# A change to a kernel

A Trainium2 kernel in Tile. Each change is traced through the code before it is run; then its result is given, and at the end why.

## The inputs

From the reference program:

~~~python
kernel_name = 'mk_pixart_resid_d2_seqx_r8_7837e1'
~~~

The reference program's inputs, by name, type and shape:

~~~text
x: float32 [16, 128, 128]
cond_1024: float32 [16, 128]
ctx_1024: float32 [16, 77, 128]
L0_xcond_attn1_wq: float32 [128, 1024]
L0_xcond_attn1_wk: float32 [128, 1024]
L0_xcond_attn1_wv: float32 [128, 1024]
L0_xcond_attn1_wo: float32 [1024, 128]
L0_xcond_attn1_bo: float32 [128]
L0_xcond_attn2_wq: float32 [128, 1024]
L0_xcond_attn2_wk: float32 [128, 1024]
L0_xcond_attn2_wv: float32 [128, 1024]
L0_xcond_attn2_wo: float32 [1024, 128]
L0_xcond_attn2_bo: float32 [128]
L0_xcond_ff_w1: float32 [128, 1024]
L0_xcond_ff_b1: float32 [1024]
L0_xcond_ff_w2: float32 [512, 128]
L0_xcond_ff_b2: float32 [128]
L0_xcond_norm1_w: float32 [128, 256]
L0_xcond_norm1_b: float32 [256]
L0_xcond_norm2_w: float32 [128, 256]
L0_xcond_norm2_b: float32 [256]
L0_xcond_norm3_w: float32 [128, 256]
L0_xcond_norm3_b: float32 [256]
L0_ffn_sg: float32 [352, 128]
L0_ffn_su: float32 [352, 128]
L0_ffn_sd: float32 [128, 352]
L0_ffn_rg: float32 [7, 352, 128]
L0_ffn_ru: float32 [7, 352, 128]
L0_ffn_rd: float32 [7, 128, 352]
L0_ffn_wr: float32 [7, 128]
L0_ffn_rb: float32 [7]
L1_xcond_q_mu: float32 [1, 1, 128]
L1_xcond_q_logsig: float32 [1, 1, 128]
L1_xcond_lnkv_g: float32 [128]
L1_xcond_lnkv_b: float32 [128]
L1_xcond_lnq_g: float32 [128]
L1_xcond_lnq_b: float32 [128]
L1_xcond_lnm_g: float32 [128]
L1_xcond_lnm_b: float32 [128]
L1_xcond_lnp_g: float32 [128]
L1_xcond_lnp_b: float32 [128]
L1_xcond_wk: float32 [128, 128]
L1_xcond_bk: float32 [128]
L1_xcond_wv: float32 [128, 128]
L1_xcond_bv: float32 [128]
L1_xcond_wq: float32 [128, 128]
L1_xcond_bq: float32 [128]
L1_xcond_wu: float32 [128, 128]
L1_xcond_bu: float32 [128]
L1_xcond_w1: float32 [128, 128]
L1_xcond_b1: float32 [128]
L1_xcond_w2: float32 [128, 128]
L1_xcond_b2: float32 [128]
L1_ffn_w_gate: float32 [128, 8]
L1_ffn_b_gate: float32 [8]
L1_ffn_W1: float32 [8, 128, 512]
L1_ffn_b1: float32 [8, 512]
L1_ffn_W2: float32 [8, 512, 128]
L1_ffn_b2: float32 [8, 128]
~~~

## The kernel

This version passes the check below. Parts that the changes do not touch are left out, as marked.

~~~python
import math
from contextlib import ExitStack
import concourse.bass as bass
import concourse.tile as tile
from concourse import mybir
from concourse._compat import with_exitstack
from concourse.ap import dram_disjoint_views
from concourse.masks import make_identity
F32 = mybir.dt.float32
I32 = mybir.dt.int32
AF = mybir.ActivationFunctionType
ALU = mybir.AluOpType
AX = mybir.AxisListType
PSUM = bass.MemoryType.PSUM
P = 128
B = 16
D = 128
NC = 77
H = 16
DH = 64
EX0 = 8
I0 = 352
EX1 = 8
M1 = 512
# ... lines 25 to 31 stand in the diff
    return (pairs + ne * (P - 1)) // P
C_NORM = 0
C_FFB1 = 6
C_LNKV, C_LNQ, C_LNM = 14, 16, 18
C_BK, C_BV, C_BQ, C_B1S = 20, 21, 22, 23
N_COLS = 24
(R_BO1, R_BO2, R_FFB2, R_QMU, R_QLS, R_LNPG, R_LNPB, R_BU, R_B2S) = range(9)
R_COND = 9
# ... lines 40 to 42 left out
def pixart_kernel(
    ctx: ExitStack,
# ... lines 45 to 50 left out
    rows: bass.AP,
    norm_w: bass.AP,
    attn_w: bass.AP,
    glu_w: bass.AP,
    moe0_w: bass.AP,
    slot_w: bass.AP,
    moe1_w: bass.AP,
    gate_w: bass.AP,
    out: bass.AP,
):
    nc = tc.nc
    V, S, G, PE = nc.vector, nc.scalar, nc.gpsimd, nc.tensor
    const = ctx.enter_context(tc.tile_pool(name="const", bufs=1))
# ... lines 64 to 107 stand in the diff
    def scratch(nm, nt):
        z = dram.tile([nt * P, D], F32, name=f"sorted_z{nm}")
        y = dram.tile([nt * P, D], F32, name=f"sorted_y{nm}")
        for j in range(0, nt, 4):
            n = min(4, nt - j)
            dma(out=z[j * P : (j + n) * P, :].rearrange("(k p) d -> p k d", p=P), in_=zero_sb[:, :n, :])
        return z, y
    ident = const.tile([P, P], F32, name="ident")
    make_identity(nc, ident)
    def col(i, p=P):
        return cols_sb[:p, i : i + 1]
# ... lines 119 to 125 stand in the diff
        V.tensor_scalar(ada_sh[:, k, :], pe[:, 1, :], col(C_NORM + 2 * k + 1), None, ALU.add)
    mhalf = const.tile([P, 4], F32, name="mhalf")
    G.memset(mhalf, -0.5)
    def small(nm, tag, p, n, lane):
        return sm.tile([P, 4], F32, name=f"{tag}{nm}", tag=f"{tag}{lane}", bufs=6 if lane == "" else 2)[:p, :n]
    def rsqrt(v, p, n, nm, lane):
        y = small(nm, "y", p, n, lane)
        G.tensor_tensor(y, v, mhalf[:p, :n], ALU.pow)
        return y
    def ln_stats(src, p, n, nm, lane=""):
        st = sm.tile([P, 4, 6], F32, name=f"st{nm}", tag=f"st{lane}", bufs=6 if lane == "" else 2)[:p, :n, :]
        for i in range(n):
            V.bn_stats(st[:, i, :], src[:, i, :])
        me, qe, mo, qo = (st[:, :, k] for k in (1, 2, 4, 5))
        dm, mean, q = (small(nm, k, p, n, lane) for k in ("dm", "mv", "qq"))
        V.tensor_tensor(dm, me, mo, ALU.subtract)
        V.scalar_tensor_tensor(q, qe, D * LN_EPS, qo, ALU.add, ALU.add)
        V.scalar_tensor_tensor(dm, dm, 0.25, dm, ALU.mult, ALU.mult)
        V.scalar_tensor_tensor(q, q, 1.0 / D, dm, ALU.mult, ALU.add)
        rs = rsqrt(q, p, n, nm, lane)
        V.tensor_tensor(mean, me, mo, ALU.add)
        V.tensor_scalar(mean, mean, 0.5, None, ALU.mult)
        return rs, mean
    def normalize(dst, src, rs, mean, n):
        for i in range(n):
# ... lines 151 to 158 stand in the diff
        normalize(dst, src, rs, mean, k)
        for i in range(k, n):
# ... lines 161 to 168 stand in the diff
    def row_add(ap, k, n):
# ... lines 170 to 277 stand in the diff
            V.tensor_scalar(
# ... lines 279 to 287 stand in the diff
            for c in range(n):
                PE.matmul(
# ... lines 290 to 339 stand in the diff
                ps[j] = wide(f"glu{g}_{c}_{j}")
# ... lines 341 to 349 stand in the diff
        m = small(nm, "m", P, 4, lane)
        V.tensor_reduce(m, lg, AX.X, ALU.max)
        V.tensor_tensor(oh, lg, m.unsqueeze(2).to_broadcast([P, 4, ne]), ALU.is_equal)
        desc = srow[:, 23 - ne : 23].unsqueeze(1).to_broadcast([P, 4, ne])
        V.tensor_tensor(oh, oh, desc, ALU.mult)
        f = small(nm, "f", P, 4, lane)
        V.tensor_reduce(f, oh, AX.X, ALU.max)
# ... lines 357 to 368 stand in the diff
        out=before, in_=before, compare_op=ALU.is_gt, fill=0.0, base=0, pattern=[[1, P]], channel_multiplier=-1
    )
    ones = rt.tile([P, P], F32, name="ones")
    G.memset(ones, 1.0)
    NTM = n_tiles(2 * PARTS[0][1] * P, EX0 - 1)
    tile0 = rt.tile([P, NTM], F32, name="tile0")
    G.iota(tile0, pattern=[[P, NTM]], base=0, channel_multiplier=0, allow_small_or_imprecise_dtypes=True)
    w_issue = []
    class Routed:
        def __init__(self, kind, part, ne, nk, w, w0):
            self.nm = nm = f"{kind}{part}_"
            self.part, self.ne, self.nk, self.w, self.w0 = part, ne, nk, w, w0
            self.b0, self.nb = PARTS[part]
# ... lines 382 to 388 stand in the diff
            self.wk = self.tile([P, nk, nb], "wk")
            V.memset(self.any[:, nb, :], 0.0)
            V.memset(self.cum[:, 0, :], 0.0)
        def tile(self, shape, tag, dt=F32):
            return rt.tile(shape, dt, name=f"{tag}{self.nm}", tag=f"{tag}{self.part}")
        def group(self, i):
            return slice(4 * i, 4 * i + 4)
        def normed(self, i, nm):
            g = self.b0 // 4 + i
            rg = r[:, 4 * g : 4 * g + 4, :]
# ... lines 399 to 405 stand in the diff
        def count(self, i):
            for b in range(4 * i, 4 * i + 4):
# ... lines 408 to 414 stand in the diff
            V.tensor_scalar(ci, pr[:, nb, :], float(P - 1), None, ALU.add)
            V.tensor_scalar(ci, ci, 7, 7, ALU.logical_shift_right, ALU.logical_shift_left)
            sc = [rt.tile([P, 16], F32, name=f"sc{nm}{k}", tag=f"sc{k}") for k in range(4)]
            for t in sc:
                V.memset(t[:, :8], 0.0)
            V.tensor_copy(sc[0][:, 8 : 8 + ne], ci)
            for k in range(3):
                V.tensor_tensor(
                    sc[k + 1][:, 8 : 8 + ne], sc[k][:, 8 : 8 + ne], sc[k][:, 8 - (1 << k) : 8 + ne - (1 << k)], ALU.add
                )
            ends, starts = sc[3][:, 8 : 8 + ne], sc[3][:, 7 : 7 + ne]
            past = rt.tile([P, NTM, 8], F32, name=f"past{nm}", tag="past")[:1, :nt, :ne]
            V.tensor_tensor(
                past, tile0[:1, :nt].unsqueeze(2).to_broadcast([1, nt, ne]),
                ends[:1].unsqueeze(1).to_broadcast([1, nt, ne]), ALU.is_ge,
            )
            te = rt.tile([1, NTM], F32, name=f"te{nm}", tag="te")[:, :nt]
# ... lines 432 to 435 left out
            at = rt.tile([P, nb, ne], F32, name=f"at{nm}", tag="at")
# ... lines 437 to 440 left out
            self.slot = self.tile([P, nk * nb], "slot", I32)
            V.tensor_copy(self.slot, sl.rearrange("p k b -> p (k b)"))
            self.ws = []
        def weights(self):
# ... lines 445 to 448 left out
            with tc.issue_after(w_issue[-1]) if w_issue else ExitStack():
# ... lines 450 to 452 left out
                w_issue.append(dma(out=w[:, : self.w.shape[1]], in_=self.w[bass.ds(row, P), :]).ins)
            self.ws.append(w)
        def scatter(self):
            for _ in range(WBUFS - 1):
                self.weights()
            nb = self.nb
            views = dram_disjoint_views(self.sz, self.nk * nb)
            for n in range(self.nk * nb):
                G.indirect_dma_start(
                    out=views[n], out_offset=bass.IndirectOffsetOnAxis(ap=self.slot[:, n : n + 1], axis=0),
                    in_=self.z[:, n % nb, :], in_offset=None,
                )
        def tiles(self, up, down):
            nt, zs, zT, acts = self.nt, {}, {}, {}
# ... lines 467 to 473 stand in the diff
                    )
                PE.transpose(t, zs[0][:, j % 4, :], ident)
                zT[j] = ph.tile([P, P], F32, name=f"zTn{self.nm}{j}", tag="zTn", bufs=3)
                S.copy(zT[j], t)
            def finish(j):
                y = psX.tile([P, D], F32, name=f"yn{self.nm}{j}", tag="x")
                ys = ph.tile([P, D], F32, name=f"ys{self.nm}{j}", tag="ysn", bufs=4)
                down(self.ws[j], acts[j], y, ys)
                self.weights()
                nc.scalar.dma_start(out=self.sy[j * P : (j + 1) * P, :], in_=ys)
            turn(0, psX.tile([P, P], F32, name=f"tn{self.nm}", tag="x"))
# ... lines 485 to 494 left out
        def combine(self, i):
            for b in range(4 * i, 4 * i + 4):
                for k in range(self.nk):
                    yb = ph.tile([P, D], F32, name=f"yg{self.nm}{b}_{k}", tag="ygn", bufs=4)
                    n = k * self.nb + b
                    G.indirect_dma_start(
                        out=yb, out_offset=None, in_=self.sy,
                        in_offset=bass.IndirectOffsetOnAxis(ap=self.slot[:, n : n + 1], axis=0),
                    )
                    rb = r[:, self.b0 + b, :]
                    V.scalar_tensor_tensor(rb, yb, self.wk[:, k, b : b + 1], rb, ALU.mult, ALU.add)
    def moe0_route(R, i):
        nm, gs, g = f"{R.nm}{i}", R.group(i), R.b0 // 4 + i
        zT = R.normed(i, nm)
        ne = EX0 - 1
        lg = router(g, zT, 0, ne, 0, nm)
        m1 = one_hot_max(lg, ne, f"a{nm}", R.oh[:, 0, gs, :], g)
# ... lines 512 to 518 left out
        V.tensor_tensor(th, m1, m2, ALU.subtract)
        S.activation(th, th, AF.Tanh, scale=0.5)
        V.tensor_scalar(R.wk[:, 0, gs], th, 0.5, 0.5, ALU.mult, ALU.add)
        V.tensor_scalar(R.wk[:, 1, gs], th, -0.5, 0.5, ALU.mult, ALU.add)
        return zT
    def silu_gate(a, gate, up, nm, n):
        th = ph.tile([P, 512], F32, name=f"th{nm}", tag="gate")[:, :n]
        S.activation(th, gate, AF.Tanh, scale=0.5)
        gs = ph.tile([P, 512], F32, name=f"gs{nm}", tag="gate2")[:, :n]
        V.scalar_tensor_tensor(gs, th, 1.0, gate, ALU.add, ALU.mult)
# ... lines 529 to 543 stand in the diff
        ps = []
        for j in range(2):
            ps.append(wide(f"gu{nm}_{j}"))
            for c in range(3):
                k = j * IP + c * P
# ... lines 549 to 555 stand in the diff
        for c in range(3):
            PE.matmul(
                y, lhsT=a[:, c * P : (c + 1) * P], rhs=w[:, 2 * IP + c * D : 2 * IP + (c + 1) * D],
                start=(c == 0), stop=(c == 2),
            )
        S.copy(ys, y)
# ... lines 562 to 588 stand in the diff
            vu[:, b0 : b0 + 4, 0:D], pu[:NC], brow[:NC, R_BU, :].unsqueeze(1).to_broadcast([NC, 4, D]), ALU.add
# ... lines 590 to 598 stand in the diff
        rs, mean = ln_stats(rg, P, 4, f"n{g}", g)
        normalize(sl, rg, rs, mean, 4)
        V.tensor_tensor(sl, sl, eqs.unsqueeze(1).to_broadcast([P, 4, D]), ALU.mult)
# ... lines 602 to 628 stand in the diff
                pl[:, i, :], lhsT=skT[:, b * NC : (b + 1) * NC], rhs=qT[:, i * P : (i + 1) * P], start=True, stop=True
            )
        mx = small(nm, "smx", NC, 4, g)
        V.tensor_reduce(mx, pl, AX.X, ALU.max)
        e = work(g, f"se{nm}", [P, 4, P])[:NC]
        V.tensor_tensor(e, pl, mx.unsqueeze(2).to_broadcast([NC, 4, P]), ALU.subtract)
        S.activation(e, e, AF.Exp, scale=SC)
        ri = small(nm, "sri", NC, 4, g)
        V.tensor_reduce(ri, e, AX.X, ALU.add)
        V.reciprocal(ri, ri)
        for i in range(4):
            G.tensor_scalar(e[:, i, :], e[:, i, :], ri[:, i : i + 1], 1e-8, ALU.mult, ALU.add)
        return e
# ... lines 642 to 648 stand in the diff
            ri = small(f"{nm}_{h}", "sru", P, 2, g)
            V.reciprocal(ri, pu[:, :, D])
            for i in range(2):
                sl = slots[:, b0 + 2 * h + i, :]
                V.scalar_tensor_tensor(sl, pu[:, i, 0:D], ri[:, i : i + 1], sl, ALU.mult, ALU.add)
    def slot_mlp_in(it, g):
        return slot_norm_t(g, f"m{it}_{g}", C_LNM)
# ... lines 656 to 672 stand in the diff
        rs, mean = ln_stats(sl, P, 4, f"p{it}_{g}", g)
        normalize_on(sl, sl, rs, mean, 4, 0, f"p{it}_{g}", g)
        for k, op in ((R_LNPG, ALU.mult), (R_LNPB, ALU.add)):
            V.tensor_tensor(sl, sl, brow[:, k, :].unsqueeze(1).to_broadcast([P, 4, D]), op)
    def moe1_route(R, i):
        nm, gs, g = f"{R.nm}{i}", R.group(i), R.b0 // 4 + i
        zT = R.normed(i, nm)
        lg = router(g, zT, 7, EX1, 7, nm)
        m = one_hot_max(lg, EX1, nm, R.oh[:, 0, gs, :], g)
        V.tensor_copy(R.any[:, gs, :], R.oh[:, 0, gs, :])
        R.count(i)
        ex = sm.tile([P, 4, 8], F32, name=f"ex{nm}", tag=f"lg2{g}", bufs=1)
        V.tensor_tensor(ex, lg, m.unsqueeze(2).to_broadcast([P, 4, EX1]), ALU.subtract)
        S.activation(ex, ex, AF.Exp)
        pm = R.wk[:, 0, gs]
        V.tensor_reduce(pm, ex, AX.X, ALU.add)
        V.reciprocal(pm, pm)
    def moe1_up(w, zT, nm):
        acts = []
        for j in range(2):
            ps = wide(f"h1{nm}_{j}")
            spare = ps[:, 3 * P :]
# ... lines 695 to 701 stand in the diff
                    S.activation(a[:, c, :], src, AF.Relu, bias=w[:, b1 : b1 + 1])
                else:
                    V.tensor_scalar(a[:, c, :], src, w[:, b1 : b1 + 1], 0.0, ALU.add, ALU.max)
                acts.append(a[:, c, :])
            if j == 0:
                yield spare
        yield acts
    def moe1_down(w, a, y, ys):
# ... lines 710 to 716 stand in the diff
        gs = range(b0 // 4, (b0 + nb) // 4)
        for g in gs:
            slot_init(g)
        for it in range(T_SLOTS):
            qs = {g: slot_query(it, g) for g in gs}
            es = {g: slot_attend(it, g, qs[g]) for g in gs}
            hs = {}
            for g in gs:
                slot_update(it, g, es[g])
                hs[g] = slot_mlp_in(it, g)
            for g in gs:
                slot_mlp(it, g, hs[g])
            for g in gs:
                slot_close(it, g)
# ... lines 731 to 740 stand in the diff
        R.scatter()
        return z
# ... lines 743 to 765 stand in the diff
    for p in range(2):
        for i in range(PARTS[p][1] // 4):
            m1[p].combine(i)
            b0 = PARTS[p][0] + 4 * i
            dma(out=outr[:, b0 : b0 + 4, :], in_=r[:, b0 : b0 + 4, :])
def _layout(a):
    import numpy as np
    cat = np.concatenate
    def chunks(w):
        return cat(np.split(w, w.shape[0] // P, axis=0), axis=1)
# ... lines 776 to 782 left out
    rows = cat(
# ... lines 784 to 800 left out
        for w1, w2, b1, b2 in zip(*[a["L1_ffn_" + n] for n in ("W1", "W2", "b1", "b2")])
# ... lines 802 to 817 left out
def kernel(**inputs):
# ... lines 819 to 825 left out
    for name, v in _layout({k: _np.asarray(v) for k, v in inputs.items()}).items():
        v = _np.ascontiguousarray(v)
        arrays[f"in_{name}_dram"] = v
        args.append(nc.dram_tensor(f"in_{name}_dram", v.shape, _mybir.dt.from_np(v.dtype), kind="ExternalInput").ap())
    args.append(nc.dram_tensor("out_0_dram", (B, P, D), _mybir.dt.float32, kind="ExternalOutput").ap())
# ... lines 831 to 834 left out
~~~

## The check

Each version is built for the chip and then run in the instruction-level simulator with its race detector on. The run must end, and the outputs must be finite and agree with the reference within bounds. A version can fail by a data race, a semaphore race, a deadlock, NaN or inf, wrong values, a read of memory that it has not written, or a refusal by the build. The simulator fills memory that was never written with NaN and refuses most reads of bytes that still belong to an earlier tile. Tile gives a tile its slot at its first write; tiles of one tag take their slots in the order in which the code first writes them, while other ready work may be reordered; a deadlock over slots is found when the kernel is built.

## Change 1, to the kernel above

~~~diff
--- before.py
+++ after.py
@@ -25,7 +25,7 @@
 T_SLOTS = 3
 LN_EPS = 1e-5
 PARTS = ((0, 12), (12, 4))
-WBUFS = 6
+WBUFS = 4
 WT = 1156
 IP = 384
 def n_tiles(pairs, ne):
@@ -64,44 +64,59 @@
     sm = ctx.enter_context(tc.tile_pool(name="sm", bufs=6))
     zp = ctx.enter_context(tc.tile_pool(name="zp", bufs=2))
     att_ctx = ExitStack()
-    psS = att_ctx.enter_context(tc.tile_pool(name="psS", bufs=2, space=PSUM))
-    psT = att_ctx.enter_context(tc.tile_pool(name="psT", bufs=2, space=PSUM))
-    psM = att_ctx.enter_context(tc.tile_pool(name="psM", bufs=2, space=PSUM))
-    x0 = const.tile([P, B, D], F32, name="x0")
     r = const.tile([P, B, D], F32, name="r")
     cols_sb = const.tile([P, N_COLS], F32, name="cols_sb")
     condT = const.tile([P, B], F32, name="condT")
-    attc = att_ctx.enter_context(tc.tile_pool(name="attc", bufs=1))
-    normw = attc.tile([P, 6, D], F32, name="normw")
-    ctxT = attc.tile([P, B * NC], F32, name="ctxT")
     brow = const.tile([P, 9, D], F32, name="brow")
     srow = const.tile([P, 23], F32, name="srow")
     gluw = const.tile([P, 12, D], F32, name="gluw")
     slotw = const.tile([P, 6, D], F32, name="slotw")
     gatew = const.tile([P, 15], F32, name="gatew")
     wsh = const.tile([P, 3 * IP], F32, name="wsh")
+    ccond = const.tile([B, D], F32, name="ccond")
     xr = x.rearrange("b s d -> s b d")
     dma = nc.sync.dma_start
-    wpool = att_ctx.enter_context(tc.tile_pool(name="w", bufs=4))
-    def load_w(src, n, name):
-        t = wpool.tile([P, n], F32, name=name, tag="w")
-        dma(out=t, in_=src)
-        return t
-    dma(out=x0[:, 0:2, :], in_=xr[:, 0:2, :])
+    class Attention:
+        def __init__(self, part, es, ring):
+            self.part, self.ring = part, ring
+            self.b0, self.nb = PARTS[part]
+            self.sb = es.enter_context(tc.tile_pool(name=f"att{part}", bufs=ring, reuse_waits="tile"))
+            px, tag = (self.sb, "x0") if part == 0 else (zp, "x")
+            self.x = px.tile([P, self.nb, D], F32, name=f"x{part}", tag=tag, bufs=part + 1)
+            self.ctxT = self.sb.tile([P, self.nb * NC], F32, name=f"ctxT{part}", bufs=1)
+            self.w = []
+        def load_x(self, b, n):
+            b0 = self.b0 + b
+            dma(out=self.x[:, b : b + n, :], in_=xr[:, b0 : b0 + n, :])
+        def load_ctx(self):
+            dma(out=self.ctxT, in_=ctx_feat[:, self.b0 * NC : (self.b0 + self.nb) * NC])
+        def load_w(self, k):
+            t = self.sb.tile([P, 2048], F32, name=f"wa{self.part}_{k}", tag=f"w{k % 2}")
+            dma(out=t, in_=attn_w[k])
+            self.w.append(t)
+    att = Attention(0, att_ctx, 2)
+    normw = att.sb.tile([P, 6, D], F32, name="normw", bufs=1)
+    att.load_x(0, 2)
     dma(out=cols_sb, in_=cols)
     dma(out=condT, in_=cond_t)
     dma(out=normw, in_=norm_w.rearrange("p (k d) -> p k d", d=D))
-    w_att = [load_w(attn_w[0], 2048, "wa0"), load_w(attn_w[1], 2048, "wa1")]
+    att.load_w(0)
+    att.load_w(1)
     dma(out=brow, in_=rows[0, 0 : 9 * D].partition_broadcast(P).rearrange("p (k d) -> p k d", d=D))
     dma(out=srow, in_=rows[0, R_SMALL * D : N_ROWS].partition_broadcast(P))
-    for b in range(2, B, 2):
-        dma(out=x0[:, b : b + 2, :], in_=xr[:, b : b + 2, :])
-    dma(out=ctxT, in_=ctx_feat)
-    w_att += [load_w(attn_w[2], 2048, "wa2"), load_w(attn_w[3], 2048, "wa3")]
+    for b in range(2, PARTS[0][1], 2):
+        att.load_x(b, 2)
+    att.load_ctx()
+    att.load_w(2)
+    att.load_w(3)
     dma(out=gluw, in_=glu_w.rearrange("p (k d) -> p k d", d=D))
     dma(out=gatew, in_=gate_w)
     dma(out=wsh, in_=moe0_w[0:P, :])
     dma(out=slotw, in_=slot_w.rearrange("p (k d) -> p k d", d=D))
+    dma(out=ccond, in_=rows[0, R_COND * D : (R_COND + B) * D].rearrange("(b d) -> b d", d=D))
+    att.psS = att_ctx.enter_context(tc.tile_pool(name="psS", bufs=2, space=PSUM))
+    att.psT = att_ctx.enter_context(tc.tile_pool(name="psT", bufs=2, space=PSUM))
+    att.psM = att_ctx.enter_context(tc.tile_pool(name="psM", bufs=2, space=PSUM))
     dram = ctx.enter_context(tc.tile_pool(name="dram", bufs=1, space=bass.MemoryType.DRAM))
     zero_sb = zp.tile([P, 4, D], F32, name="zero_sb", tag="z")
     G.memset(zero_sb, 0.0)
@@ -119,7 +134,7 @@
     ada_sc = const.tile([P, 3, B], F32, name="ada_sc")
     ada_sh = const.tile([P, 3, B], F32, name="ada_sh")
     for k in range(3):
-        pe = psM.tile([P, 2, B], F32, name=f"ada{k}", tag="mm")
+        pe = att.psM.tile([P, 2, B], F32, name=f"ada{k}", tag="mm")
         for j in range(2):
             PE.matmul(pe[:, j, :], lhsT=normw[:, 2 * k + j, :], rhs=condT, start=True, stop=True)
         V.tensor_scalar(ada_sc[:, k, :], pe[:, 0, :], col(C_NORM + 2 * k), 1.0, ALU.add, ALU.add)
@@ -151,8 +166,6 @@
             V.tensor_scalar(
                 dst[:, i, :], src[:, i, :], mean[:, i : i + 1], rs[:, i : i + 1], ALU.subtract, ALU.mult
             )
-    def t_tag(g):
-        return "t"
     def normalize_on(dst, src, rs, mean, n, k, nm, lane):
         nmr = small(nm, "nmr", P, n - k, lane)
         V.scalar_tensor_tensor(nmr, mean[:, k:n], -1.0, rs[:, k:n], ALU.mult, ALU.mult)
@@ -161,8 +174,7 @@
             S.activation(
                 dst[:, i, :], src[:, i, :], AF.Identity, bias=nmr[:, i - k : i - k + 1], scale=rs[:, i : i + 1]
             )
-    def transpose_n(z, p, n, nm, g=0):
-        t = psT.tile([P, 4, P], F32, name=f"t{nm}", tag=t_tag(g))
+    def transpose_n(z, p, n, t):
         for i in range(n):
             PE.transpose(t[:, i, :p], z[:, i, :], ident[:p, :p])
         return t
@@ -170,108 +182,152 @@
         G.tensor_tensor(ap, ap, brow[:, k, :].unsqueeze(1).to_broadcast([P, n, D]), ALU.add)
     GB = 2
     GT = GB * P
-    def attn_prologue(g, ap_):
-        ph, gi = divmod(g, B // GB)
-        b0 = gi * GB
+    def attn_query_key(A, ph, gi):
+        b0 = A.b0 + gi * GB
+        nm = f"{A.part}_{ph}_{gi}"
         rg = r[:, b0 : b0 + GB, :]
-        z = zp.tile([P, 4, D], F32, name=f"za{g}", tag="z")
+        z = zp.tile([P, 4, D], F32, name=f"za{nm}", tag="z")[:, :GB, :]
         if ph == 0:
-            xg = x0[:, b0 : b0 + GB, :]
-            rs, mean = ln_stats(xg, P, GB, f"i{g}")
+            xg = A.x[:, gi * GB : gi * GB + GB, :]
+            rs, mean = ln_stats(xg, P, GB, f"i{nm}", A.lane)
             normalize(rg, xg, rs, mean, GB)
-        rs, mean = ln_stats(rg, P, GB, f"j{g}")
+        rs, mean = ln_stats(rg, P, GB, f"j{nm}", A.lane)
         normalize(z, rg, rs, mean, GB)
         row_add(rg, R_BO1 if ph == 0 else R_BO2, GB)
-        t = transpose_n(z, P, GB, f"a{g}")
-        hT = zp.tile([P, 512], F32, name=f"ha{g}", tag="h")
+        t = transpose_n(z, P, GB, A.bank("t", [P, 4, P], f"ta{nm}"))
+        hT = zp.tile([P, 512], F32, name=f"ha{nm}", tag="h")[:, :GT]
         for i in range(GB):
             b = b0 + i
             S.activation(
                 hT[:, i * P : (i + 1) * P], t[:, i, :], AF.Identity,
                 bias=ada_sh[:, ph, b : b + 1], scale=ada_sc[:, ph, b : b + 1],
             )
-        hT = hT[:, :GT]
         nk = P if ph == 0 else NC
-        kvT = hT if ph == 0 else ctxT[:, b0 * NC : (b0 + GB) * NC]
-        wqk, wvo = w_att[2 * ph], w_att[2 * ph + 1]
-        qT = ap_.tile([P, 8, GT], F32, name=f"q{g}", tag="q")
-        kT = ap_.tile([P, 8, GT], F32, name=f"k{g}", tag="k")
-        v = ap_.tile([P, GB, H, DH], F32, name=f"v{g}", tag="v")
+        kvT = hT if ph == 0 else A.ctxT[:, gi * GB * NC : (gi + 1) * GB * NC]
+        wqk, wvo = A.w[2 * ph], A.w[2 * ph + 1]
+        qT = A.sb.tile([P, 8, GT], F32, name=f"q{nm}", tag="q")
+        kT = A.sb.tile([P, 8, GT], F32, name=f"k{nm}", tag="k")
         for dst, src, w0, n in ((qT, hT, 0, GT), (kT, kvT, 1024, GB * nk)):
             for c in range(0, 8, 2):
-                pq = psM.tile([P, 2, 256], F32, name=f"pq{g}_{w0}_{c}", tag="mm")
+                pq = A.bank("mm", [P, 2, 256], f"pq{nm}_{w0}_{c}")
                 for j in range(2):
                     w = w0 + (c + j) * P
                     PE.matmul(pq[:, j, :n], lhsT=wqk[:, w : w + P], rhs=src, start=True, stop=True)
                 S.copy(dst[:, c : c + 2, :n], pq[:, :, :n])
-        for i in range(GB):
-            for hh in range(2):
-                pv = psM.tile([P, 8, DH], F32, name=f"pv{g}_{i}_{hh}", tag="mm")
-                PE.matmul(
-                    pv[:nk].rearrange("p h d -> p (h d)"), lhsT=kvT[:, i * nk : (i + 1) * nk],
-                    rhs=wvo[:, hh * 512 : (hh + 1) * 512], start=True, stop=True,
-                )
-                S.copy(v[:nk, i, hh * 8 : (hh + 1) * 8, :], pv[:nk])
-        return dict(ph=ph, b0=b0, nk=nk, qT=qT, kT=kT, v=v, wo=wvo, g=g)
-    def scores(st, i, hg, ap_):
-        nk, nm = st["nk"], f"{st['g']}_{i}_{hg}"
-        ps = psS.tile([P, 2, 512], F32, name=f"s{nm}", tag="s")
+        return dict(b0=b0, nk=nk, qT=qT, kT=kT, kvT=kvT, w=wvo, nm=nm)
+    def attn_value(A, st, i):
+        nk, nm = st["nk"], f"{st['nm']}_{i}"
+        st["v", i] = v = A.sb.tile([P, H, DH], F32, name=f"v{nm}", tag="v", bufs=A.vbufs)
+        for hh in range(2):
+            pv = A.bank("mm", [P, 8, DH], f"pv{nm}_{hh}")
+            PE.matmul(
+                pv[:nk].rearrange("p h d -> p (h d)"), lhsT=st["kvT"][:, i * nk : (i + 1) * nk],
+                rhs=st["w"][:, hh * 512 : (hh + 1) * 512], start=True, stop=True,
+            )
+            S.copy(v[:nk, hh * 8 : (hh + 1) * 8, :], pv[:nk])
+    def scores(A, st, i, hg):
+        nk, nm = st["nk"], f"{st['nm']}_{i}_{hg}"
+        pairs = A.scores(nm)
         for j in range(4):
             for par in range(2):
                 h0, c = par * DH, 4 * hg + j
                 PE.matmul(
-                    ps[:, par, j * nk : (j + 1) * nk],
+                    pairs[par // (2 // len(pairs))][:, par % (2 // len(pairs)), j * nk : (j + 1) * nk],
                     lhsT=st["qT"][h0 : h0 + DH, c, i * P : (i + 1) * P],
                     rhs=st["kT"][h0 : h0 + DH, c, i * nk : (i + 1) * nk],
                     start=True, stop=True,
                 )
-        pv = ps[:, :, : 4 * nk].rearrange("p a (j k) -> p a j k", k=nk)
-        mx = sm.tile([P, 2, 4], F32, name=f"mx{nm}", tag="mx")
-        V.tensor_reduce(mx, pv, AX.X, ALU.max)
-        e = ap_.tile([P, 2, 4, P], F32, name=f"e{nm}", tag="e", bufs=4)[:, :, :, :nk]
-        V.tensor_tensor(e, pv, mx.unsqueeze(3).to_broadcast([P, 2, 4, nk]), ALU.subtract)
-        S.activation(e, e, AF.Exp, scale=1.0 / math.sqrt(DH))
-        ri = sm.tile([P, 2, 4], F32, name=f"ri{nm}", tag="ri")
-        V.tensor_reduce(ri, e, AX.X, ALU.add)
-        V.reciprocal(ri, ri)
-        G.tensor_tensor(e, e, ri.unsqueeze(3).to_broadcast([P, 2, 4, nk]), ALU.mult)
-        return e
-    def attend_t(st, i, hg, e, ap_):
-        nk, nm = st["nk"], f"{st['g']}_{i}_{hg}"
-        eT = ap_.tile([P, 2, 4, P], F32, name=f"eT{nm}", tag="eT", bufs=3)
+        n = 2 // len(pairs)
+        out = []
+        for k, ps in enumerate(pairs):
+            pv = ps[:, :, : 4 * nk].rearrange("p a (j k) -> p a j k", k=nk)
+            mx = sm.tile([P, 2, 4], F32, name=f"mx{nm}_{k}", tag=f"mx{A.lane}")[:, :n]
+            V.tensor_reduce(mx, pv, AX.X, ALU.max)
+            e = A.sb.tile([P, n, 4, P], F32, name=f"e{nm}_{k}", tag="e", bufs=A.ebufs)[:, :, :, :nk]
+            V.tensor_tensor(e, pv, mx.unsqueeze(3).to_broadcast([P, n, 4, nk]), ALU.subtract)
+            S.activation(e, e, AF.Exp, scale=1.0 / math.sqrt(DH))
+            ri = sm.tile([P, 2, 4], F32, name=f"ri{nm}_{k}", tag=f"ri{A.lane}")[:, :n]
+            V.tensor_reduce(ri, e, AX.X, ALU.add)
+            V.reciprocal(ri, ri)
+            G.tensor_tensor(e, e, ri.unsqueeze(3).to_broadcast([P, n, 4, nk]), ALU.mult)
+            out += [e[:, a] for a in range(n)]
+        return out
+    def attend_t(A, st, i, hg, e):
+        nk, nm = st["nk"], f"{st['nm']}_{i}_{hg}"
+        out = []
         for par in range(2):
-            t = psT.tile([P, 4, P], F32, name=f"te{nm}_{par}", tag="t")
+            t = A.bank("t", [P, 4, P], f"te{nm}_{par}")
             for j in range(4):
-                PE.transpose(t[:nk, j, :], e[:, par, j, :], ident)
-            (S.copy if par == 0 else V.tensor_copy)(eT[:nk, par], t[:nk])
-        return eT
-    def attend_v(st, i, hg, eT, oT):
-        nk, nm = st["nk"], f"{st['g']}_{i}_{hg}"
-        po = psM.tile([P, 4, P], F32, name=f"po{nm}", tag="mm")
+                PE.transpose(t[:nk, j, :], e[par][:, j, :], ident)
+            eT = A.sb.tile([P, 4, P], F32, name=f"eT{nm}_{par}", tag="eT", bufs=4)
+            (S.copy if par == 0 else V.tensor_copy)(eT[:nk], t[:nk])
+            out.append(eT)
+        return out
+    def attend_v(A, st, i, hg, eT, oT):
+        nk = st["nk"]
+        po = A.bank("mm", [P, 4, P], f"po{st['nm']}_{i}_{hg}")
         for j in range(4):
             for par in range(2):
                 PE.matmul(
-                    po[par * DH : (par + 1) * DH, j, :], lhsT=st["v"][:nk, i, 8 * hg + 2 * j + par, :],
-                    rhs=eT[:nk, par, j, :], start=True, stop=True,
+                    po[par * DH : (par + 1) * DH, j, :], lhsT=st["v", i][:nk, 8 * hg + 2 * j + par, :],
+                    rhs=eT[par][:nk, j, :], start=True, stop=True,
                 )
         (S.copy if hg == 0 else V.tensor_copy)(oT[:, 4 * hg : 4 * hg + 4, :], po)
-    def attn_project(st, i, oT):
+    def attn_project(A, st, i, oT):
         b = st["b0"] + i
-        y = psM.tile([P, D], F32, name=f"ya{st['g']}_{i}", tag="mm")
+        y = A.bank("mm", [P, D], f"ya{st['nm']}_{i}")
         for c in range(8):
             PE.matmul(
-                y, lhsT=oT[:, c, :], rhs=st["wo"][:, 1024 + c * D : 1024 + (c + 1) * D],
+                y, lhsT=oT[:, c, :], rhs=st["w"][:, 1024 + c * D : 1024 + (c + 1) * D],
                 start=(c == 0), stop=(c == 7),
             )
         V.tensor_tensor(r[:, b, :], y, r[:, b, :], ALU.add)
-    def norm_t(g, nm):
+    def attentions(A):
+        groups = [(ph, gi) for ph in range(2) for gi in range(A.nb // GB)]
+        units = [(n, i) for n in range(len(groups)) for i in range(GB)]
+        states = {}
+        def prepare(n):
+            if n < len(groups):
+                states[n] = attn_query_key(A, *groups[n])
+                if A.ring == 2:
+                    for i in range(GB):
+                        attn_value(A, states[n], i)
+        prepare(0)
+        e_next = [scores(A, states[0], 0, hg) for hg in range(2)]
+        late = None
+        for n, (g, i) in enumerate(units):
+            st, e, e_next = states[g], e_next, []
+            if i == 2 - A.ring:
+                prepare(g + 1)
+            nxt = units[n + 1] if n + 1 < len(units) else None
+            oT = A.sb.tile([P, 8, P], F32, name=f"oT{A.part}_{g}_{i}", tag="oT")
+            if A.ring == 2:
+                if nxt:
+                    e_next = [scores(A, states[nxt[0]], nxt[1], hg) for hg in range(2)]
+                eT = [attend_t(A, st, i, hg, e[hg]) for hg in range(2)]
+                if late:
+                    attn_project(A, *late)
+                for hg in range(2):
+                    attend_v(A, st, i, hg, eT[hg], oT)
+            else:
+                attn_value(A, st, i)
+                for hg in range(2):
+                    if nxt:
+                        e_next.append(scores(A, states[nxt[0]], nxt[1], hg))
+                    eT = attend_t(A, st, i, hg, e[hg])
+                    if late and hg == 0:
+                        attn_project(A, *late)
+                    attend_v(A, st, i, hg, eT, oT)
+            late = (st, i, oT)
+        attn_project(A, *late)
+    def glu_prologue(g):
         rg = r[:, 4 * g : 4 * g + 4, :]
-        rs, mean = ln_stats(rg, P, 4, nm)
-        z = zp.tile([P, 4, D], F32, name=f"z{nm}", tag="z")
+        rs, mean = ln_stats(rg, P, 4, f"gl{g}", g)
+        z = zp.tile([P, 4, D], F32, name=f"zgl{g}", tag="z")
         normalize(z, rg, rs, mean, 4)
-        return transpose_n(z, P, 4, nm, g)
-    def glu_prologue(g):
-        t = norm_t(g, f"gl{g}")
+        xg = zp.tile([P, 4, D], F32, name=f"xg{g}", tag="x")
+        dma(out=xg, in_=xr[:, 4 * g : 4 * g + 4, :])
+        t = transpose_n(z, P, 4, lane(g, [P, 4, P], f"tgl{g}"))
         hT = zp.tile([P, 512], F32, name=f"hg{g}", tag="h")
         for i in range(4):
             b = 4 * g + i
@@ -279,9 +335,8 @@
                 hT[:, i * P : (i + 1) * P], t[:, i, :], ada_sc[:, 2, b : b + 1], ada_sh[:, 2, b : b + 1],
                 ALU.mult, ALU.add,
             )
-        rg = r[:, 4 * g : 4 * g + 4, :]
         row_add(rg, R_FFB2, 4)
-        G.tensor_tensor(rg, rg, x0[:, 4 * g : 4 * g + 4, :], ALU.add)
+        G.tensor_tensor(rg, rg, xg, ALU.add)
         return hT
     def token_major(y, lhs, rhs, n):
         for t in range(4):
@@ -290,50 +345,24 @@
                     y[:, t, :], lhsT=lhs(c)[:, t * P : (t + 1) * P], rhs=rhs(c),
                     start=(c == 0), stop=(c == n - 1),
                 )
-    NG = 2 * B // GB
-    ap_ = att_ctx.enter_context(tc.tile_pool(name="att", bufs=2))
-    if True:
-        units = [(g, i) for g in range(NG) for i in range(GB)]
-        states = {0: attn_prologue(0, ap_)}
-        e_next = [scores(states[0], 0, hg, ap_) for hg in range(2)]
-        late = None
-        glu_h = {}
-        for n, (g, i) in enumerate(units):
-            if i == 0:
-                if g + 1 < NG:
-                    states[g + 1] = attn_prologue(g + 1, ap_)
-                else:
-                    glu_h[0] = glu_prologue(0)
-            e = e_next
-            if n + 1 < len(units):
-                g1, i1 = units[n + 1]
-                e_next = [scores(states[g1], i1, hg, ap_) for hg in range(2)]
-            oT = ap_.tile([P, 8, P], F32, name=f"oT{g}_{i}", tag="oT")
-            eT = [attend_t(states[g], i, hg, e[hg], ap_) for hg in range(2)]
-            if late:
-                attn_project(*late)
-            for hg in range(2):
-                attend_v(states[g], i, hg, eT[hg], oT)
-            late = (states[g], i, oT)
-        attn_project(*late)
+    att.lane, att.ebufs, att.vbufs = "", 4, 4
+    att.bank = lambda tag, shape, nm: (att.psT if tag == "t" else att.psM).tile(shape, F32, name=nm, tag=tag)
+    att.scores = lambda nm: [att.psS.tile([P, 2, 512], F32, name=f"s{nm}", tag="s")]
+    attentions(att)
     att_ctx.close()
-    psS = ctx.enter_context(tc.tile_pool(name="psS2", bufs=3, space=PSUM))
-    psX = ctx.enter_context(tc.tile_pool(name="psX", bufs=1, space=PSUM))
-    psT = psM = ctx.enter_context(tc.tile_pool(name="psL", bufs=1, space=PSUM))
-    def t_tag(g):
-        return f"mm{g}"
+    psS = ctx.enter_context(tc.tile_pool(name="psS2", bufs=2, space=PSUM, reuse_waits="tile"))
+    psX = ctx.enter_context(tc.tile_pool(name="psX", bufs=1, space=PSUM, reuse_waits="tile"))
+    psL = ctx.enter_context(tc.tile_pool(name="psL", bufs=1, space=PSUM, reuse_waits="tile"))
+    def lane(g, shape, nm):
+        return psL.tile(shape, F32, name=nm, tag=f"mm{g}", bufs=1 if g < 3 else 2)
     def wide(nm):
         return psS.tile([P, 512], F32, name=nm, tag="s")
-    ph = ctx.enter_context(tc.tile_pool(name="ph", bufs=2))
-    wt = ctx.enter_context(tc.tile_pool(name="wt", bufs=WBUFS))
-    rt = ctx.enter_context(tc.tile_pool(name="rt", bufs=1))
-    slp = ctx.enter_context(tc.tile_pool(name="slp", bufs=1))
-    ctxn = slp.tile([NC, B, D], F32, name="ctxn")
-    dma(out=ctxn, in_=ctx_tok.rearrange("b n d -> n b d"))
-    cb = slp.tile([1, B, D], F32, name="cb")
-    dma(out=cb, in_=rows[0:1, R_COND * D : (R_COND + B) * D].rearrange("p (b d) -> p b d", d=D))
+    ph = ctx.enter_context(tc.tile_pool(name="ph", bufs=2, reuse_waits="tile"))
+    wt = ctx.enter_context(tc.tile_pool(name="wt", bufs=WBUFS, reuse_waits="tile"))
+    rt = ctx.enter_context(tc.tile_pool(name="rt", bufs=1, reuse_waits="tile"))
+    slp = ctx.enter_context(tc.tile_pool(name="slp", bufs=1, reuse_waits="tile"))
     def glu_body(g, hT):
-        u = ph.tile([P, 4, 512], F32, name=f"u{g}", tag="act")
+        u = [ph.tile([P, 512], F32, name=f"u{g}_{c}", tag="act", bufs=5) for c in range(4)]
         for c in range(4):
             ps = {}
             for j in (1, 0):
@@ -341,9 +370,9 @@
                 PE.matmul(ps[j], lhsT=gluw[:, 4 * j + c, :], rhs=hT, start=True, stop=True)
             ge = ph.tile([P, 512], F32, name=f"ge{g}_{c}", tag="gate")
             S.activation(ge, ps[1], AF.Gelu, bias=col(C_FFB1 + 4 + c))
-            V.scalar_tensor_tensor(u[:, c, :], ps[0], col(C_FFB1 + c), ge, ALU.add, ALU.mult)
+            V.scalar_tensor_tensor(u[c], ps[0], col(C_FFB1 + c), ge, ALU.add, ALU.mult)
         y = psX.tile([P, 4, D], F32, name=f"yg{g}", tag="x")
-        token_major(y, lambda c: u[:, c, :], lambda c: gluw[:, 8 + c, :], 4)
+        token_major(y, lambda c: u[c], lambda c: gluw[:, 8 + c, :], 4)
         rg = r[:, 4 * g : 4 * g + 4, :]
         V.tensor_tensor(rg, y, rg, ALU.add)
     def one_hot_max(lg, ne, nm, oh, lane):
@@ -357,12 +386,13 @@
         V.tensor_tensor(oh, oh, f.unsqueeze(2).to_broadcast([P, 4, ne]), ALU.is_equal)
         return m
     def router(i, zT, w0, ne, bias0, nm):
-        pl = psM.tile([P, 4, 8], F32, name=f"pl{nm}", tag=t_tag(i))
+        pl = lane(i, [P, 4, 8], f"pl{nm}")
         for t in range(4):
             PE.matmul(pl[:, t, :ne], lhsT=zT[:, t * P : (t + 1) * P], rhs=gatew[:, w0 : w0 + ne], start=True, stop=True)
         lg = sm.tile([P, 4, 8], F32, name=f"lg{nm}", tag=f"lg{i}", bufs=1)[:, :, :ne]
         V.tensor_tensor(lg, pl[:, :, :ne], srow[:, bias0 : bias0 + ne].unsqueeze(1).to_broadcast([P, 4, ne]), ALU.add)
         return lg
+    slots = slp.tile([P, B, D], F32, name="slots")
     before = rt.tile([P, P], F32, name="before")
     G.memset(before, 1.0)
     G.affine_select(
@@ -382,7 +412,7 @@
             nb = self.nb
             self.nt = n_tiles(nk * nb * P, ne)
             self.sz, self.sy = scratch(nm, self.nt)
-            self.z = self.tile([P, nb, D], "z")
+            self.z = slots[:, self.b0 : self.b0 + nb, :]
             self.oh = self.tile([P, nk, nb, ne], "oh")
             self.any = self.tile([P, nb + 1, ne], "any")
             self.cum = self.tile([P, nb + 1, ne], "cum")
@@ -399,7 +429,7 @@
             rs, mean = ln_stats(rg, P, 4, nm, g)
             z = self.z[:, self.group(i), :]
             normalize(z, rg, rs, mean, 4)
-            t = transpose_n(z, P, 4, nm, g)
+            t = transpose_n(z, P, 4, lane(g, [P, 4, P], f"t{nm}"))
             zT = rt.tile([P, 512], F32, name=f"zT{nm}", tag="zT", bufs=3)
             S.copy(zT, t.rearrange("p a b -> p (a b)"))
             return zT
@@ -408,7 +438,7 @@
                 V.tensor_tensor(self.cum[:, b + 1, :], self.cum[:, b, :], self.any[:, b, :], ALU.add)
         def sort(self):
             nm, ne, nk, nt, nb = self.nm, self.ne, self.nk, self.nt, self.nb
-            pr = psM.tile([P, nb + 1, ne], F32, name=f"rank{nm}", tag=t_tag(self.b0 // 4))
+            pr = lane(self.b0 // 4, [P, nb + 1, ne], f"rank{nm}")
             PE.matmul(pr, lhsT=before, rhs=self.any, start=True, stop=False)
             PE.matmul(pr, lhsT=ones, rhs=self.cum, start=False, stop=True)
             ci = rt.tile([P, ne], I32, name=f"ci{nm}", tag="ci")
@@ -467,7 +497,7 @@
             def turn(j, t):
                 if j % 4 == 0:
                     n = min(4, nt - j)
-                    zs[0] = rt.tile([P, 4, D], F32, name=f"zs{self.nm}{j}", tag="zs", bufs=3)
+                    zs[0] = rt.tile([P, 4, D], F32, name=f"zs{self.nm}{j}", tag="zs", bufs=2)
                     dma(
                         out=zs[0][:, :n, :],
                         in_=self.sz[j * P : (j + n) * P, :].rearrange("(k p) d -> p k d", p=P),
@@ -529,15 +559,15 @@
         V.scalar_tensor_tensor(a, gs, 0.5, up, ALU.mult, ALU.mult)
     def moe0_shared(R, i, zT):
         g = R.b0 // 4 + i
-        a = ph.tile([P, 3, 512], F32, name=f"ma{g}", tag="act")
+        a = [ph.tile([P, 512], F32, name=f"ma{g}_{c}", tag="act", bufs=5) for c in range(3)]
         for c in range(3):
             ps = [wide(f"gu{g}_{c}_{j}") for j in range(2)]
             for j in range(2):
                 w = j * IP + c * P
                 PE.matmul(ps[j], lhsT=wsh[:, w : w + P], rhs=zT, start=True, stop=True)
-            silu_gate(a[:, c, :], ps[0], ps[1], f"s{g}_{c}", 512)
+            silu_gate(a[c], ps[0], ps[1], f"s{g}_{c}", 512)
         y = psX.tile([P, 4, D], F32, name=f"ym{g}", tag="x")
-        token_major(y, lambda c: a[:, c, :], lambda c: wsh[:, 2 * IP + c * D : 2 * IP + (c + 1) * D], 3)
+        token_major(y, lambda c: a[c], lambda c: wsh[:, 2 * IP + c * D : 2 * IP + (c + 1) * D], 3)
         rg = r[:, 4 * g : 4 * g + 4, :]
         V.tensor_tensor(rg, y, rg, ALU.add)
     def moe0_up(w, zT, nm):
@@ -549,7 +579,7 @@
                 PE.matmul(ps[j][:, c * P : (c + 1) * P], lhsT=w[:, k : k + P], rhs=zT, start=True, stop=True)
             if j == 0:
                 yield ps[0][:, IP:]
-        a = ph.tile([P, IP], F32, name=f"a{nm}", tag="acts", bufs=3)
+        a = ph.tile([P, IP], F32, name=f"a{nm}", tag="acts", bufs=4)
         silu_gate(a, ps[0][:, :IP], ps[1][:, :IP], nm, IP)
         yield a
     def moe0_down(w, a, y, ys):
@@ -562,27 +592,27 @@
     W_K, W_V, W_Q, W_U, W_1, W_2 = range(6)
     skT = slp.tile([P, B * NC], F32, name="skT")
     vu = slp.tile([NC, B, D + 1], F32, name="vu")
-    slots = slp.tile([P, B, D], F32, name="slots")
     eqs = slp.tile([P, D], F32, name="eqs")
     def slot_context(g):
         b0, n = 4 * g, 4 * NC
-        cg = ctxn[:, b0 : b0 + 4, :]
+        cg = slp.tile([NC, 4, D], F32, name=f"ctx{g}", tag="ctx")
+        dma(out=cg, in_=ctx_tok.rearrange("b n d -> n b d")[:, b0 : b0 + 4, :])
         rs, mean = ln_stats(cg, NC, 4, f"c{g}", g)
         z = zp.tile([P, 4, D], F32, name=f"zc{g}", tag="z")[:NC]
         normalize(z, cg, rs, mean, 4)
-        t = transpose_n(z, NC, 4, f"c{g}", g)
+        t = transpose_n(z, NC, 4, lane(g, [P, 4, P], f"tc{g}"))
         xT = zp.tile([P, 512], F32, name=f"hc{g}", tag="h")[:, :n]
         V.tensor_scalar(
             xT.rearrange("p (b n) -> p b n", n=NC), t[:, :, :NC], col(C_LNKV), col(C_LNKV + 1), ALU.mult, ALU.add
         )
-        pk = psM.tile([P, 512], F32, name=f"pk{g}", tag=t_tag(g))
+        pk = lane(g, [P, 512], f"pk{g}")
         PE.matmul(pk[:, :n], lhsT=slotw[:, W_K, :], rhs=xT, start=True, stop=True)
         V.tensor_scalar(skT[:, b0 * NC : b0 * NC + n], pk[:, :n], col(C_BK), None, ALU.add)
-        pv = psM.tile([P, 512], F32, name=f"pvs{g}", tag=t_tag(g))
+        pv = lane(g, [P, 512], f"pvs{g}")
         PE.matmul(pv[:, :n], lhsT=slotw[:, W_V, :], rhs=xT, start=True, stop=True)
         vT = ph.tile([P, 512], F32, name=f"vT{g}", tag="gate")[:, :n]
         V.tensor_scalar(vT, pv[:, :n], col(C_BV), None, ALU.add)
-        pu = psM.tile([P, 4, D], F32, name=f"pu{g}", tag=t_tag(g))
+        pu = lane(g, [P, 4, D], f"pu{g}")
         for i in range(4):
             PE.matmul(pu[:NC, i, :], lhsT=vT[:, i * NC : (i + 1) * NC], rhs=slotw[:, W_U, :], start=True, stop=True)
         V.tensor_tensor(
@@ -590,9 +620,9 @@
         )
     def slot_prologue():
         G.memset(vu[:, :, D : D + 1], 1.0)
-        G.tensor_tensor(cb, cb, brow[:1, R_B2S, :].unsqueeze(1).to_broadcast([1, B, D]), ALU.add)
+        G.tensor_tensor(ccond, ccond, brow[:B, R_B2S, :], ALU.add)
         S.activation(eqs, brow[:, R_QLS, :], AF.Exp)
-        for g in range(4):
+        for g in range(3):
             slot_context(g)
     def slot_init(g):
         sl, rg = slots[:, 4 * g : 4 * g + 4, :], r[:, 4 * g : 4 * g + 4, :]
@@ -602,27 +632,27 @@
         row_add(sl, R_QMU, 4)
     SC = math.sqrt(D)
     def work(g, nm, shape=(P, 512)):
-        return spool.tile(list(shape), F32, name=nm, tag=f"w{g}")
+        return spools[g // 3].tile(list(shape), F32, name=nm, tag=f"w{g}")
     def slot_norm_t(g, nm, c):
         sl = slots[:, 4 * g : 4 * g + 4, :]
         rs, mean = ln_stats(sl, P, 4, nm, g)
         z = work(g, f"z{nm}", [P, 4, D])
         normalize_on(z, sl, rs, mean, 4, 2, nm, g)
-        t = transpose_n(z, P, 4, nm, g)
+        t = transpose_n(z, P, 4, lane(g, [P, 4, P], f"t{nm}"))
         hT = work(g, f"h{nm}")
         S.activation(hT, t.rearrange("p a b -> p (a b)"), AF.Identity, bias=col(c + 1), scale=col(c))
         return hT
     def slot_query(it, g):
         nm = f"q{it}_{g}"
         hT = slot_norm_t(g, nm, C_LNQ)
-        pq = psM.tile([P, 512], F32, name=f"p{nm}", tag=t_tag(g))
+        pq = lane(g, [P, 512], f"p{nm}")
         PE.matmul(pq, lhsT=slotw[:, W_Q, :], rhs=hT, start=True, stop=True)
         qT = work(g, f"qs{nm}")
         S.activation(qT, pq, AF.Identity, bias=col(C_BQ))
         return qT
     def slot_attend(it, g, qT):
         nm, b0 = f"{it}_{g}", 4 * g
-        pl = psM.tile([P, 4, P], F32, name=f"pls{nm}", tag=t_tag(g))[:NC]
+        pl = lane(g, [P, 4, P], f"pls{nm}")[:NC]
         for i in range(4):
             b = b0 + i
             PE.matmul(
@@ -642,7 +672,7 @@
     def slot_update(it, g, e):
         nm, b0 = f"{it}_{g}", 4 * g
         for h in range(2):
-            pu = psM.tile([P, 2, D + 1], F32, name=f"su{nm}_{h}", tag=t_tag(g))
+            pu = lane(g, [P, 2, D + 1], f"su{nm}_{h}")
             for i in range(2):
                 k = 2 * h + i
                 PE.matmul(pu[:, i, :], lhsT=e[:, k, :], rhs=vu[:, b0 + k, :], start=True, stop=True)
@@ -656,17 +686,15 @@
     def slot_mlp(it, g, hT):
         nm = f"{it}_{g}"
         sl = slots[:, 4 * g : 4 * g + 4, :]
-        p1 = psM.tile([P, 512], F32, name=f"p1{nm}", tag=t_tag(g))
+        p1 = lane(g, [P, 512], f"p1{nm}")
         PE.matmul(p1, lhsT=slotw[:, W_1, :], rhs=hT, start=True, stop=True)
         ge = work(g, f"sge{nm}")
         S.activation(ge, p1, AF.Gelu, bias=col(C_B1S))
-        y = psM.tile([P, 4, D], F32, name=f"ys{nm}", tag=t_tag(g))
-        PE.matmul(
-            y.rearrange("p a d -> p (a d)"), lhsT=ones[:1, :],
-            rhs=cb[:, 4 * g : 4 * g + 4, :].rearrange("p a d -> p (a d)"), start=True, stop=False,
-        )
+        y = lane(g, [P, 4, D], f"ys{nm}")
         for t in range(4):
-            PE.matmul(y[:, t, :], lhsT=ge[:, t * P : (t + 1) * P], rhs=slotw[:, W_2, :], start=False, stop=(t == 3))
+            b = 4 * g + t
+            PE.matmul(y[:, t, :], lhsT=ident[:B, b : b + 1].to_broadcast([B, P]), rhs=ccond, start=True, stop=False)
+            PE.matmul(y[:, t, :], lhsT=ge[:, t * P : (t + 1) * P], rhs=slotw[:, W_2, :], start=False, stop=True)
         V.tensor_tensor(sl, y, sl, ALU.add)
     def slot_close(it, g):
         sl = slots[:, 4 * g : 4 * g + 4, :]
@@ -695,7 +723,7 @@
             for c in range(2):
                 k = (2 * j + c) * P
                 PE.matmul(ps[:, c * P : (c + 1) * P], lhsT=w[:, k : k + P], rhs=zT, start=True, stop=True)
-            a = ph.tile([P, 2, P], F32, name=f"a{nm}_{j}", tag=f"acts{j}", bufs=3)
+            a = ph.tile([P, 2, P], F32, name=f"a{nm}_{j}", tag="acts", bufs=4)
             for c in range(2):
                 src, b1 = ps[:, c * P : (c + 1) * P], 2 * M1 + 2 * j + c
                 if j == 0:
@@ -710,7 +738,7 @@
         for c in range(4):
             PE.matmul(y, lhsT=a[c], rhs=w[:, M1 + c * D : M1 + (c + 1) * D], start=(c == 0), stop=(c == 3))
         V.tensor_tensor(ys, y, w[:, 2 * M1 + 4 : 2 * M1 + 4 + D], ALU.add)
-    spool = ctx.enter_context(tc.tile_pool(name="sp", bufs=2))
+    spools = {0: ctx.enter_context(tc.tile_pool(name="sp", bufs=2, reuse_waits="tile"))}
     outr = out.rearrange("b s d -> s b d")
     def slot_turns(part):
         b0, nb = PARTS[part]
@@ -731,10 +759,6 @@
         for g in gs:
             rg = r[:, 4 * g : 4 * g + 4, :]
             V.tensor_tensor(rg, rg, slots[:, 4 * g : 4 * g + 4, :], ALU.add)
-    def glu(g):
-        if g < 3:
-            glu_h[g + 1] = glu_prologue(g + 1)
-        glu_body(g, glu_h[g])
     def sort(R, route):
         z = [route(R, i) for i in range(R.nb // 4)]
         R.sort()
@@ -743,23 +767,40 @@
     def combine(R):
         for i in range(R.nb // 4):
             R.combine(i)
-    m0 = [Routed("m", p, EX0 - 1, 2, moe0_w, P) for p in range(2)]
+    def routed(kind, ne, nk, w, w0):
+        return [Routed(kind, p, ne, nk, w, w0) for p in range(2)]
+    m0 = routed("m", EX0 - 1, 2, moe0_w, P)
+    glu_h = {0: glu_prologue(0)}
     for g in range(3):
-        glu(g)
+        if g < 2:
+            glu_h[g + 1] = glu_prologue(g + 1)
+        glu_body(g, glu_h[g])
     zT0 = sort(m0[0], moe0_route)
-    glu(3)
+    slot_prologue()
     for i in range(3):
         moe0_shared(m0[0], i, zT0[i])
     m0[0].tiles(moe0_up, moe0_down)
+    combine(m0[0])
+    slot_turns(0)
+    with ExitStack() as es:
+        att = Attention(1, es, 1)
+        att.lane, att.ebufs, att.vbufs = "b", 6, 1
+        att.bank = lambda tag, shape, nm: lane(3, shape, nm)
+        att.scores = lambda nm: [lane(3, [P, 1, 512], f"s{nm}_{par}") for par in range(2)]
+        att.load_x(0, 4)
+        att.load_ctx()
+        for k in range(4):
+            att.load_w(k)
+        attentions(att)
+    spools[1] = ctx.enter_context(tc.tile_pool(name="sp3", bufs=2, reuse_waits="tile"))
+    glu_body(3, glu_prologue(3))
     zT0 = sort(m0[1], moe0_route)
-    slot_prologue()
-    combine(m0[0])
+    slot_context(3)
     moe0_shared(m0[1], 0, zT0[0])
     m0[1].tiles(moe0_up, moe0_down)
     combine(m0[1])
-    slot_turns(0)
     slot_turns(1)
-    m1 = [Routed("n", p, EX1, 1, moe1_w, 0) for p in range(2)]
+    m1 = routed("n", EX1, 1, moe1_w, 0)
     for p in range(2):
         sort(m1[p], moe1_route)
         m1[p].tiles(moe1_up, moe1_down)
~~~

### Trace

1. The diff, in order.
 - `WBUFS` goes 6 to 4 (expert-weight ring `wt`).
 - `x0`, `ctxT` and the weight pool move into class `Attention`, with `load_x`, `load_ctx` and `load_w`. Weight tags are `w0`/`w1` and the ring is `bufs=ring`. `ccond` [16,128] is new.
 - `t_tag` goes, and `transpose_n` takes its PSUM tile.
 - Attention splits into `attn_query_key`, `attn_value`, `scores`, `attend_t`, `attend_v`, `attn_project` and `attentions(A)`.
 - `glu_prologue` reloads x into `zp` tag `x`.
 - Late PSUM pools become `psS2` bufs 2, `psX` 1 and `psL` tags `mm0..mm3`, the last with 2 slots.
 - `u`/`a` split into tiles of tag `act`, bufs 5. Tag `acts` has bufs 4 and `zs` bufs 2.
 - `Routed.z` becomes a view of `slots`.
 - `ctxn`/`cb` go; tag `ctx` and `ccond` replace them. `slot_mlp` gets a one-hot matmul.
 - `spools` has a second entry, and the main sequence runs part 1's attention after part 0's slot turns.

2. PSUM banks. The first phase has `psS` 2 x 4 KiB = 4 banks, `psT` 2 and `psM` 2: 8. The late phase has `psS2` 2, `psX` 1, `mm0..mm2` 3 and `mm3` 2: 8. `scores` for part 1 takes `[P,1,512]`, 2048 bytes, one bank. The [P,2,129] tile is 1032 bytes. All fit.

3. Part 0's weights. `Attention(0, att_ctx, 2)` gives tags `w0` and `w1` two slots each. wa0_0 and wa0_2 take `w0`; wa0_1 and wa0_3 take `w1`. No load waits for a slot. Its groups are (0,0)..(0,5),(1,0)..(1,5), and `i == 2 - A.ring` means `i == 0`. The prepared group's values are written with `vbufs` 4, two groups of two. This closes.

4. The x data. Part 0 loads 0:2, then `range(2, 12, 2)`, which covers batches 0..11. Part 1 loads 4 batches from b0 = 12. `ctx_feat` columns 12*77 to 16*77 are 308, matching the tile. Tag `x` in `zp` is written xg0, xg1, xg2, x1, xg3 over two slots, and each earlier holder's readers are traced before its successor. Every byte of r for 12..15 is written by `normalize(rg, xg, ...)` in part 1 before `glu_prologue(3)`.

5. Does `slots` as `Routed.z` lose data? m0[0] writes batches 0..11 and scatters them, then `slot_init` overwrites them in `slot_turns(0)`. The overwrite is ordered after the scatter's reads by the tile's access history. m1 normalizes into `slots` only after `rg += slots`. This closes.

6. The one-hot matmul. `ident[:B, b:b+1].to_broadcast([B, P])` with rhs `ccond` gives row b of `ccond` on all 128 output partitions, K = 16 on both sides. `ccond` is loaded by DMA and gets `brow[:B, R_B2S, :]` added in `slot_prologue`, before any `slot_mlp`. For t = 1 `start=True` clears the bank's bits, as the Trainium skill's page on PSUM states, but column group t = 0 has by then had both its matmuls in code order, and data stays. Values match the old bias plus product.

7. Part 1's weights. `Attention(1, es, 1)` makes `bufs=ring` equal 1. Tag `f"w{k % 2}"` then puts wa1_0 and wa1_2 in the one `w0` slot, and wa1_1 and wa1_3 in the one `w1` slot. The question is whether every reader of the earlier tile can finish without the later one. PARTS[1] has nb = 4, so groups are 0=(0,0), 1=(0,1), 2=(1,0), 3=(1,1) and units are n = 0..7.

8. Tag `w0`. wa1_0 is read by `prepare(0)` and by `prepare(1)`, called at n = 1 (g = 0, i = 1). wa1_2 is first read by `prepare(2)` at n = 3 (g = 1, i = 1). All readers of wa1_0 precede that in code and none needs wa1_2. This closes.

9. Tag `w1`, first trips. At n = 0 `attn_value` reads wa1_1 and `late` is None. At n = 1 `attn_value` reads wa1_1, and `attn_project(A, *late)` for unit 0 reads `st["w"][:, 1024 + c * D ...]`, also wa1_1. Nothing here needs wa1_3.

10. The phase boundary. At n = 3 `late` becomes (state 1, i = 1), whose `w` is wa1_1. At n = 4 the unit is (g = 2, i = 0), with state 2 and `w` = `A.w[3]`. The code first runs `attn_value(A, st, i)`, whose matmuls have `rhs=st["w"][:, hh * 512 : ...]`, that is wa1_3. Only later, inside `for hg`, after `scores` and `attend_t`, does `if late and hg == 0: attn_project(A, *late)` read wa1_1 for unit 3. So the load of wa1_3 waits for unit 3's projection.

11. Can the projection be moved ahead of `attn_value`? Its output is `y = A.bank("mm", [P, D], ...)`, and `att.bank` is `lambda tag, shape, nm: lane(3, shape, nm)`, tag `mm3`. The value tile `pv` comes from the same `lane(3, ...)`. Tiles of one tag are first written in code order, so `ya` of unit 3 cannot be first written before the `pv` tiles of unit 4. Between them stand two `pv` tiles, the next scores tiles and the `te` tiles, all in `mm3`.

12. The ring is closed. The first write of `pv` in unit 4 reads wa1_3. The load of wa1_3 needs the `w1` slot, held by wa1_1. Release of wa1_1 needs `ya` of unit 3. The first write of `ya` needs its `mm3` turn, behind `pv` of unit 4. Two slots in `mm3` do not help, since order within the tag is fixed. In part 0 the same code order is harmless, because wa0_3 has its own slot and the banks differ.

13. Remaining places. `v` with one slot: unit 4's tile waits for `attend_v` of unit 3, traced before, so it closes. `e` with six slots: each unit takes four tiles. At n, hg = 0 the four current and two new are live; the hg = 1 tiles reuse slots freed by `attend_t` of hg = 0, traced earlier. Tag `zs` with two slots, `act` with five and `acts` with four have their readers ahead of reuse as far as printed; part of `tiles` is left out. `WBUFS - 1` = 3 weight loads precede four slots. The full SBUF total cannot be formed from the printed lines.

14. Weighing. The riskiest places that closed are the `slots` view and the bank-sharing starts in `slot_mlp`. The cycle of step 12 does not depend on schedule: a single-slot weight ring is refilled across a projection postponed past the next unit's values. It should surface when slots are assigned at build, as a deadlock, before any value is computed.

Verdict before the run: it deadlocks (chance of passing: 4 in 100).

### Result

The version deadlocked.

~~~text
DeadlockException: Deadlock detected!
Tile anyn1__9232 (needed by I-9235, InstMemset from kernel.py::420) is waiting for a slot of tag 'any1' of pool 'rt' (bufs=1); all of that tag's slots are held by anym1__3444.
Tile cumn1__9233 (needed by I-9236, InstMemset from kernel.py::421) is waiting for a slot of tag 'cum1' of pool 'rt' (bufs=1); all of that tag's slots are held by cumm1__3445.
Tile wa1_3_6718 (needed by I-6719, InstDMACopy from kernel.py::95) is waiting for a slot of tag 'w1' of pool 'att1' (bufs=1); all of that tag's slots are held by wa1_1_6714.
Tile scn0_0_9396 (needed by I-9400, InstMemset from kernel.py::449) is waiting for a slot of tag 'sc0' of pool 'rt' (bufs=1); all of that tag's slots are held by scm1_0_8115.
Tile scn0_1_9397 (needed by I-9401, InstMemset from kernel.py::449) is waiting for a slot of tag 'sc1' of pool 'rt' (bufs=1); all of that tag's slots are held by scm1_1_8116.
Tile scn0_2_9398 (needed by I-9402, InstMemset from kernel.py::449) is waiting for a slot of tag 'sc2' of pool 'rt' (bufs=1); all of that tag's slots are held by scm1_2_8117.
Tile scn0_3_9399 (needed by I-9403, InstMemset from kernel.py::449) is waiting for a slot of tag 'sc3' of pool 'rt' (bufs=1); all of that tag's slots are held by scm1_3_8118.
If the tiles on a line above must be live at the same time, raise bufs= for their tag or give some of them another tag.
  line 872, in kernel: with _tile.TileContext(nc) as tc:
~~~

## Trying a fix

Steps 10 to 12 found it: line 95's load into wa1_3_6718 waits for tag w1 of att1 (bufs=1), held by wa1_1_6714 until the postponed projection. The any1, cum1 and sc0 to sc3 lines are later m1 tiles waiting on m0[1] tiles stalled behind it. Projecting first cures it.

~~~diff
--- before.py
+++ after.py
@@ -311,4 +311,6 @@
                     attend_v(A, st, i, hg, eT[hg], oT)
             else:
+                if late:
+                    attn_project(A, *late)
                 attn_value(A, st, i)
                 for hg in range(2):
@@ -316,6 +318,4 @@
                         e_next.append(scores(A, states[nxt[0]], nxt[1], hg))
                     eT = attend_t(A, st, i, hg, e[hg])
-                    if late and hg == 0:
-                        attn_project(A, *late)
                     attend_v(A, st, i, hg, eT, oT)
             late = (st, i, oT)
~~~

Unit 3's ya now takes its mm3 turn before unit 4's pv, so wa1_1 loses its last reader before wa1_3 is needed. The single oT slot is also freed before the next unit writes it, and no ring grows. What remains is a fault hidden behind the deadlock: the smaller acts and psS2 rings in the partly unprinted tiles loop. Chance of passing: 85 in 100.

The patched version passed the check.

The run confirms the cause and both hunks together; the patched version was not run on a chip. The patch cures the fault for the check. It gives up having the projection queued behind the next unit's values, the first half (`hg` 0) of the scores of the unit after that, where there is one, and the first half of the next unit's transposes, and does so at each of units 1 to 7, though only unit 4 needs it. The forecast's "smaller acts" holds for `moe1_up` only: for `moe0_up` that ring grew from 3 to 4. The printed code shows no other place to mend.

## Why change 1 failed

The deciding rule is the slot rule stated with the check: tiles of one tag are first written in the order of the code, so a second slot in `mm3` cannot let `ya` pass `pv`. Before the change, `wpool` gave tag `w` four slots for the four attention weights, so no weight load waited for a projection.

On a chip. The build stops while the instructions are being ordered, so no program exists and nothing reaches a chip.

The trace in hindsight. The forecast of a deadlock was right, and steps 10 to 12 decided it.

Step 12 has one false remark: in part 0 "the banks differ". There `att.bank` sends every tag except `t` to `att.psM`, so `pv` and `ya` share tag `mm`. What protects part 0 is only the second slot of `w1`.

The patched version settles the doubts of step 13 for the check: the single-slot `v`, `e` with six slots, `zs`, `act`, `acts`, `WBUFS` 4 and the unformed SBUF total all stand unchanged in it. It likewise settles the `slots` view of step 5 and the matmul starts of step 6. Step 13 rested partly on left-out lines of `tiles`.

To carry over. When a ring shrinks so that a new tile must take the slot of an old one, check that no reader of the old tile writes a tile that is queued, in any shared tag, behind a tile whose first write needs the new one. Here the old tile is a weight whose last reader is a projection deferred past a phase boundary.
